# A change to a kernel

A Trainium2 kernel in raw Bass. Each change is traced through the code before it is run; then its result is given, and at the end why.

## The inputs

The reference program's inputs, by name, type and shape:

~~~text
x: float32 [16, 56, 256]
ctx_2048: float32 [16, 1500, 256]
L0_attn_w_qkv: float32 [768, 256]
L0_attn_w_out: float32 [256, 256]
L0_attn_w_c1: float32 [64, 256]
L0_attn_w_c2: float32 [1, 64]
L0_xattn_wq: float32 [256, 256]
L0_xattn_bq: float32 [256]
L0_xattn_wkv: float32 [512, 256]
L0_xattn_bkv: float32 [512]
L0_xattn_wp: float32 [256, 256]
L0_xattn_bp: float32 [256]
L0_ffn_gate_w: float32 [256, 8]
L0_ffn_gate_b: float32 [8]
L0_ffn_w1: float32 [8, 256, 1024]
L0_ffn_b1: float32 [8, 1024]
L0_ffn_w2: float32 [8, 1024, 256]
L0_ffn_b2: float32 [8, 256]
~~~

## The kernel

This version passes the check below. Parts that the changes do not touch are left out, as marked.

~~~python
from contextlib import ExitStack
import math
import numpy as np
import concourse.bass as bass
from concourse import mybir
ALU = mybir.AluOpType
ACT = mybir.ActivationFunctionType
AX = mybir.AxisListType
F32 = mybir.dt.float32
F32R = mybir.dt.float32r
BF16 = mybir.dt.bfloat16
F16 = mybir.dt.float16
U32 = mybir.dt.uint32
I32 = mybir.dt.int32
B, S, D = 16, 56, 256
M = 1500
H, DH = 16, 16
E, F = 8, 1024
P = 128
CH = D // P
SP = 64
TILES = B * SP // P
HG = P // DH
PD = 2 * DH
KS = 3 * PD
KA = KS + 2
PAIRS = H // 2
QW = 2 * S
VW = DH + 1
CHUNKS, MC = 3, 500
MT = 125
TPC = MC // MT
UNITS = 4 * CHUNKS
FT = F // P
A_STEPS = 15
GT = 2 * B * S // P + E - 1
REGION = B * S // P
XT = E * REGION + GT - 2 * B * S // P
DUMP = XT * P
ROUTE = 14
EARLY = 5
XW = D + 4
EPS = 1e-5
ROUND = 12582912.0
SHIFT = 4096.0
MASKED = -1e30
BANK_S = 0
BANK_T = 3
BANK_O = 5
BANK_KV = 6
XG_BANK, H_BANK = 0, 1
Y_BANKS = (6, 5)
BANK_A = 7
W_BANKS = ((BANK_S + 1, BANK_S + 2), (BANK_T, BANK_T + 1))
def decoder_layer(nc, x_tok, x_T, ctx_T, w_qkv_T, w_out_T, wq, bq_row, w_kv_T, bk_col, bv_row, wp, bp_row,
                  gate_w, gate_b_row, w1, b1, w2, b2, rope_cos, rope_sin, head_mask, pair_mask, causal, ident, iota_row, sel,
                  before, valid, dump, iota_tiles, out):
    with ExitStack() as ctx:
        def sb(name, shape, dt=F32):
            return ctx.enter_context(nc.sbuf_tensor(name, shape, dt))[:]
        def sem(name):
            return ctx.enter_context(nc.semaphore(name))
        ps = ctx.enter_context(nc.psum_tensor("ps", [P, 8, 512], F32))
# ... lines 64 to 72 left out
        before16 = sb("before16", [P, P], BF16)
        ones16 = sb("ones16", [P, P], BF16)
# ... lines 75 to 81 left out
        acc = x1_all
# ... lines 83 to 124 left out
        def sb(name, shape, dt=F32):
            return attention.enter_context(nc.sbuf_tensor(name, shape, dt))[:]
# ... lines 127 to 205 left out
        w_am = sm[:, 0:CH, 0:2]
        w_s = sm[:, CH:2 * CH, 0:2]
        w_rs = sm[:, 2 * CH:3 * CH, 0:2]
        attention.close()
        sb = whole
        w2_sb = sb("w2_sb", [P, E, FT, D])
        sb("to_keys", [P, 496])
        w1_sb = sb("w1_sb", [P, 2, CH, F])
        xg = sb("xg", [P, 2, XW])
        xgT = sb("xgT", [P, 2, CH, P])
        y_sb = sb("y_sb", [P, 2, D])
        sb("to_values", [P, 6392])
        b2_all = sb("b2_all", [P, E, D])
        hT = sb("hT", [P, 2, FT, P])
        g_b2 = sb("g_b2", [P, 4, D])
        kv_in = sem("kv_in")
        dec_in = sem("dec_in")
        small_in = sem("small_in")
        w_nat_in = sem("w_nat_in")
        x_in = sem("x_in")
        ctx_in = [sem(f"ctx_in{k}") for k in range(2)]
        out_done = sem("out_done")
        set_dve = sem("set_dve")
        set_pe = sem("set_pe")
        set_act = sem("set_act")
        set_pool = sem("set_pool")
        ctx_hi_done = sem("ctx_hi_done")
        ctx_lo_done = sem("ctx_lo_done")
        unit_done = sem("unit_done")
        k_hi_done = sem("k_hi_done")
        unit_out = sem("unit_out")
# ... lines 237 to 309 left out
        b_tx2_done = sem("b_tx2_done")
        b_x2T_done = sem("b_x2T_done")
        b_gate_done = sem("b_gate_done")
        b_lg_done = sem("b_lg_done")
        p_dve = sem("p_dve")
        p_pe = sem("p_pe")
        p_pool = sem("p_pool")
        count_early = sem("count_early")
        w2_in = sem("w2_in")
        w2_ahead = sem("w2_ahead")
        route = sem("route")
        w1_in = [sem(f"w1_in{i}") for i in range(2)]
        xs_zeroed = sem("xs_zeroed")
        sums_set = sem("sums_set")
        sums_last = sem("sums_last")
        tail_set = sem("tail_set")
        spare_zeroed = sem("spare_zeroed")
        scattered = sem("scattered")
        scattered_last = sem("scattered_last")
        xg_in = [sem(f"xg_in{i}") for i in range(2)]
        b1_in = sem("b1_in")
        b2_in = sem("b2_in")
        added = sem("added")
        gate_step = sem("gate_step")
        gate_done = sem("gate_done")
        row_read = sem("row_read")
        tx_done = sem("tx_done")
        xgT_done = sem("xgT_done")
        m1_done = sem("m1_done")
        b1_out = sem("b1_out")
        gelu_done = sem("gelu_done")
        m2_done = sem("m2_done")
        y_ready = sem("y_ready")
        sum_in = [sem(f"sum_in{q}") for q in range(TILES // 2)]
        f_mean = sem("f_mean")
# ... lines 345 to 349 left out
        k_dram = nc.dram_tensor("k_dram", (CH + 1, P, 2, MC), F16).ap()
        xs = nc.dram_tensor("xs", (DUMP + 2 * TILES * P, XW), F32).ap()
        sums = nc.dram_tensor("sums", ((TILES + 1) * P, D), F32).ap()
# ... lines 353 to 355 left out
        FOR_KV = [(wkv_raw, w_kv_T), (bk_sb[:], bk_col), (bv_b[:], bv_row)]
        FOR_DEC = [(wqkv_sb[:], w_qkv_T), (cos_sb[:], rope_cos), (sin_sb[:], rope_sin), (id32[:], ident),
                   (hmask[:], head_mask), (pmask[:], pair_mask), (causal_sb[:], causal), (wout_sb[:], w_out_T)]
        SMALL = [(bq_b[:], bq_row), (bp_b[:], bp_row), (gw_sb[:], gate_w),
                 (gb_b[:], gate_b_row), (sel_sb[:], sel), (before32, before), (valid_sb[:], valid),
                 (dump_sb[:], dump), (iota_t[:], iota_tiles), (iota8[:], iota_row)]
        KEYS, VALUES = (0, 1), (2, 3)
        FIRST_UNITS = {0: (1,), 2: (2,), 4: (3, 4), 9: (5, 6), 12: (7,), 13: (8,)}
        W_GRID, W_INT, W_SCALED = (2, 10), (6, 17), 17
        UNIT = ((0, 0), (0, 2), (0, 1), (0, 3), (1, 2), (1, 0), (2, 0), (1, 3), (1, 1), (2, 2), (2, 3), (2, 1))
        KEY_UNITS = [u for u in range(UNITS) if UNIT[u][1] in KEYS]
        C_FREE = (9 - UNITS, 0, 4)
        def home(k, t):
            return BANK_S if t == 0 and k in (2, 4, 6) else BANK_A
        def key_place(par, c, g):
            return g if g == 1 else 2 * ((par + c) % 2)
        def key_turn(b, c, g):
            n = CHUNKS * b + c
            return n if g == 1 else n // 2
        def unit_slots(slot):
            edges = [0, 1, 3, 4, 6, 7, 9, 10, UNITS]
            return list(range(edges[slot - 1], edges[slot]))
        B_SLOTS = {5: 1, 6: 2, 9: 3, 10: 4, 11: 5, 13: 6, 14: 7, 15: 8}
        B_TAILS = {2: 0, 9: 3}
        B_TAILS_BEHIND = {2: 1, 8: 2}
        B_SLOTS_LAST = {4: 1, 5: 2, 8: 4, 9: 5, 10: 6, 11: 7, 12: 8}
        B_TAILS_LAST = {2: 0, 6: 2, 7: 3}
        B_TAILS_BEHIND_LAST = {2: 1}
        A_AT = {s: s - 1 for s in range(1, 6)} | {8: 5, 9: 6, 10: 8} | {s: s - 2 for s in range(11, 2 + A_STEPS)}
        A_AT_ACT = {s: k for s, k in A_AT.items() if k not in (4, 9)} | {6: 4, 12: 9}
        A_AT_DVE = {s: k for s, k in A_AT.items() if k not in (5, 6, 8)} | {7: 5}
# ... lines 387 to 389 left out
        def _(dve):
            V = nc.vector
# ... lines 392 to 395 left out
            def weights_grid(n):
                a, shape = W_GRID[n], [P, CH, D]
                am, s, rs = w_am[:, :, n], w_s[:, :, n], w_rs[:, :, n]
                V.tensor_reduce(am, w_nat[n], AX.X, ALU.max, apply_absolute_value=True).then_inc(set_dve, 1)
                dve.wait_ge(set_dve, a + 1)
                V.tensor_scalar(s, am, 1.0 / 127.0, 1e-8, ALU.mult, ALU.max).then_inc(set_dve, 1)
                dve.wait_ge(set_dve, a + 2)
                V.reciprocal(rs, s).then_inc(set_dve, 1)
                dve.wait_ge(set_dve, a + 3)
                V.tensor_tensor(w_t[n], w_nat[n], rs.unsqueeze(2).to_broadcast(shape), ALU.mult).then_inc(set_dve, 1)
            def weights_int8(n):
                a = W_INT[n]
                dve.wait_ge(set_dve, a)
                V.tensor_scalar(w_t[n], w_t[n], ROUND, ROUND - 127.0, ALU.add, ALU.max).then_inc(set_dve, 1)
                dve.wait_ge(set_dve, a + 1)
                V.tensor_scalar(w_int[n], w_t[n], ROUND + 127.0, ROUND, ALU.min, ALU.subtract).then_inc(set_dve, 1)
                for c in range(CH):
                    V.tensor_scalar(w_diag[n][:, c], id32[:], w_s[:, c, n:n + 1], None, ALU.mult).then_inc(set_dve, 1)
            def ctx_hi_step(b, j, c, first=False):
                k = (CHUNKS * j + c) % 2
                dve.wait_ge(ctx_in[k], 8 * (CHUNKS * b + c - k) + 16)
                if not first:
                    dve.wait_ge(unit_done, UNITS * b + C_FREE[c])
                V.tensor_copy(ctx_hi[:, k], ctx_raw[:, k]).then_inc(ctx_hi_done, 1)
            def unit_step(b, par, u):
                c, g = UNIT[u]
                if g in KEYS:
                    i = key_place(par, c, g)
                    dve.wait_ge(unit_done, UNITS * b + u + 1)
                    dve.wait_ge(k_hi_done, len(KEY_UNITS) * b + KEY_UNITS.index(u) + 1)
                    V.scalar_tensor_tensor(k_two[:, i, 1], ps[:, BANK_KV, 0:MC], bk_sb[:, g:g + 1], k_two[:, i, 0],
                                           ALU.add, ALU.subtract).then_inc(unit_out, 1)
            def max_step(b, p):
                n = PAIRS * b + p + 1
                dve.wait_ge(s_done, n)
                V.tensor_reduce(negmax[0:QW], ps[0:QW, BANK_S:BANK_S + CHUNKS, 0:MC], AX.XY, ALU.max,
                                negate=True).then_inc(max_done, 1)
            def max_by_bank(b, p):
                for c in range(CHUNKS):
                    dve.wait_ge(s_part, CHUNKS * (p - 1) + c + 1)
                    V.tensor_reduce(neg_part[0:QW, c:c + 1], ps[0:QW, BANK_S + c, 0:MC], AX.X, ALU.max,
                                    negate=True).then_inc(max_part, 1)
                dve.wait_ge(max_part, CHUNKS * p)
                V.tensor_reduce(negmax[0:QW], neg_part[0:QW], AX.X, ALU.min).then_inc(max_done, 1)
                dve.wait_ge(row_done, PAIRS * b + p)
            def row_halves(b, p):
                n = PAIRS * b + p + 1
                dve.wait_ge(max_done, n)
                V.tensor_scalar(nm_row[0:QW, KS:KS + 1], negmax[0:QW], 1.0 / SHIFT, None, ALU.mult).then_inc(nm_hi_done, 1)
                dve.wait_ge(nm_hi_done, n)
                V.scalar_tensor_tensor(nm_row[0:QW, KS + 1:KA], negmax[0:QW], 1.0 / SHIFT, nm_row[0:QW, KS:KS + 1],
                                       ALU.mult, ALU.subtract).then_inc(nm_lo_done, 1)
            def o_step(t):
                dve.wait_ge(o_back_done, t + 1)
                o = ps[:, BANK_O, 0:H * VW].rearrange("p (h d) -> p h d", d=VW)
                V.reciprocal(rsum[:].unsqueeze(2), o[:, :, DH:VW]).then_inc(rsum_done, 1)
                dve.wait_ge(rsum_done, t + 1)
                V.tensor_tensor(o_all[:, t].rearrange("p (h d) -> p h d", h=H), o[:, :, 0:DH],
                                rsum[:].unsqueeze(2).to_broadcast([P, H, DH]), ALU.mult).then_inc(o_read, 1)
                dve.wait_ge(o_read, t + 1)
                V.tensor_tensor(o_all[:, t], o_all[:, t], bv_b[:], ALU.add).then_inc(o_done, 1)
# ... lines 457 to 522 left out
            def a_tail(k, t):
                if k == 4:
                    dve.wait_ge(a_masked, 2 * t + 2)
                    V.tensor_reduce(a_mx[:], a_s, AX.X, ALU.max).then_inc(a_max_done, 1)
                    dve.wait_ge(a_max_done, t + 1)
                    V.tensor_tensor(a_s, a_s, a_mx[:].unsqueeze(2).to_broadcast([P, H, SP]), ALU.subtract).then_inc(a_sub_done, 1)
            def first_shift(half):
                hs = slice(HG * half, HG * half + HG)
                dve.wait_ge(a_masked, half + 1)
                V.tensor_reduce(a_mx[:, hs], a_s[:, hs], AX.X, ALU.max).then_inc((h0_max, a_max_done)[half], 1)
                dve.wait_ge((h0_max, a_max_done)[half], 1)
                V.tensor_tensor(a_s[:, hs], a_s[:, hs], a_mx[:, hs].unsqueeze(2).to_broadcast([P, HG, SP]),
                                ALU.subtract).then_inc((h0_sub, a_sub_done)[half], 1)
# ... lines 536 to 545 left out
            def kbd_part(j):
                dve.wait_ge(a_qkT_done, 1)
                for g in range(CH):
                    V.tensor_tensor(a_kbd[:, j, g], a_qkT[:, CH + g, SP * j:SP * j + SP].unsqueeze(1).to_broadcast([P, HG, SP]),
                                    hmask[:].unsqueeze(2).to_broadcast([P, HG, SP]), ALU.mult).then_inc(a_kbd_done, 1)
            def b_step(k, t):
                if k == 2:
                    dve.wait_ge(b_p_done, t + 1)
                    V.scalar_tensor_tensor(b_y, ps[:, BANK_A, 0:D], b_s[:], swp_b[:], ALU.mult, ALU.mult).then_inc(b_sum, 1)
                elif k == 5:
                    dve.wait_ge(b_gate_done, t + 1)
                    V.tensor_tensor(lg_all[:, bass.ds(t, 1)].rearrange("p a e -> p (a e)"), ps[:, BANK_A, 0:E], gb_b[:],
                                    ALU.add).then_inc(b_lg_done, 1)
                    dve.wait_ge(b_x2_kept, t + 1)
                elif k == 6:
                    n = ROUTE * t
                    lg = lg_all[:, t]
                    dve.wait_ge(b_lg_done, t + 1)
                    V.max(r_top[:], lg).then_inc(route, 1)
                    dve.wait_ge(route, n + 1)
                    V.max_index(r_idx[:], r_top[:], lg).then_inc(route, 1)
                    if t > 0:
                        dve.wait_ge(p_pool, t)
                    V.tensor_tensor(r_gap[:], r_top[:, 1:2], r_top[:, 0:1], ALU.subtract).then_inc(route, 1)
                    dve.wait_ge(route, n + 2)
                    V.tensor_copy(r_idxf[:], r_idx[:]).then_inc(route, 1)
                    dve.wait_ge(route, n + 4)
                    for i in range(2):
                        V.tensor_scalar(r_sel[:, i], iota8[:], r_idxf[:, i:i + 1], valid_sb[:], ALU.is_equal, ALU.mult).then_inc(route, 1)
                    dve.wait_ge(route, n + 6)
                    V.tensor_tensor(oh16[:], r_sel[:, 0], r_sel[:, 1], ALU.add).then_inc(route, 1)
                    V.tensor_copy(rows_all[:, t, D + 2:D + 3], r_idxf[:, 0:1]).then_inc(route, 1)
                elif k == 7:
                    n = ROUTE * t
                    dve.wait_ge(p_pe, t + 1)
                    V.tensor_tensor(r_slots[:], ps[:, BANK_A, 0:E], base8[:], ALU.add).then_inc(route, 1)
                    dve.wait_ge(route, n + 9)
                    for i in range(2):
                        V.tensor_tensor(r_prod[:, i], r_sel[:, i], r_slots[:], ALU.mult).then_inc(route, 1)
                    dve.wait_ge(route, n + 11)
                    V.tensor_reduce(r_slot[:], r_prod[:], AX.X, ALU.add).then_inc(route, 1)
                    dve.wait_ge(route, n + 12)
                    V.tensor_tensor(slot_scatter[:, t], r_slot[:], dump_sb[:, t], ALU.add).then_inc(route, 1)
                elif k == 8:
                    if t < TILES - 1:
                        V.tensor_tensor(ohsum[:], ohsum[:], oh16[:], ALU.add).then_inc(route, 1)
                        dve.wait_ge(route, ROUTE * t + 14)
# ... lines 593 to 623 left out
            def row_tails():
                dve.wait_ge(set_pool, 16)
                V.tensor_reduce(p_back[:, 0:1], before16[:], AX.X, ALU.add).then_inc(tail_set, 1)
                dve.wait_ge(tail_set, 1)
                V.tensor_scalar(p_back[:, 1:2], p_back[:, 0:1], -1.0, float(P), ALU.mult, ALU.add).then_inc(tail_set, 1)
                V.tensor_scalar(p_back[:, 2:3], p_back[:, 0:1], -1.0, float((TILES + 1) * P - 1), ALU.mult, ALU.add).then_inc(tail_set, 1)
                dve.wait_ge(tail_set, 3)
                V.tensor_scalar(rows_all[:, :, D], iota_t[:, 0:TILES], float(P), p_back[:, 1:2], ALU.mult, ALU.add).then_inc(tail_set, 1)
                V.tensor_copy(rows_all[:, :, D + 3], zeros[:, 0:TILES]).then_inc(tail_set, 1)
            n = [0]
            def own(ins):
                ins.then_inc(p_dve, 1)
                n[0] += 1
            def settle():
                dve.wait_ge(p_dve, n[0])
            def ends_of(counts):
                src = counts
                for i, step in enumerate((1, 2, 4)):
                    own(V.tensor_tensor(scan_e[:, i % 2, 4:], scan_e[:, src, 4:], scan_e[:, src, 4 - step:4 + E - step], ALU.add))
                    settle()
                    src = i % 2
                return scan_e[:, src, 4:]
            def early_counts():
                dve.wait_ge(count_early, 1)
                own(V.tensor_scalar(n_full[:], ps[:, BANK_KV, 0:E], 1.0 / P, 0.5 / P - 0.5, ALU.mult, ALU.add))
                settle()
                own(V.tensor_scalar(scan_e[:, 2, 4:], n_full[:], ROUND, ROUND, ALU.add, ALU.subtract))
                settle()
                own(V.tensor_copy(n_full[:], scan_e[:, 2, 4:]))
                ends_of(2)
# ... lines 654 to 769 left out
            V.tensor_scalar(bq_b[:], bq_b[:], DH ** -0.5, None, ALU.mult).then_inc(set_dve, 1)
            V.tensor_scalar(base8[:], iota8[:], float(REGION * P), None, ALU.mult).then_inc(set_dve, 1)
            dve.wait_ge(set_dve, W_SCALED)
            unit_step(0, 0, 6)
# ... lines 774 to 788 left out
            def xgT_step(g):
                dve.wait_ge(tx_done, g + 1)
                if g < 2:
                    dve.wait_ge(st_done, CHUNKS * PAIRS * (B - 1))
                V.tensor_copy(xgT[:, g % 2], ps[:, XG_BANK, 0:D].rearrange("p (c n) -> p c n", c=CH)).then_inc(xgT_done, 1)
            def gate(g):
                row, q = xg[:, g % 2], g % 4
                one = slice(q, q + 1)
                if g == EARLY:
                    dve.wait_ge(p_dve, at["late tiles known"])
                V.scalar_tensor_tensor(g_num[:, one], row[:, D + 2:D + 3], e_sum[:, g:g + 1], row[:, D + 1:D + 2],
                                       ALU.is_equal, ALU.max).then_inc(gate_step, 1)
                V.tensor_scalar(g_den[:, one], row[:, D + 1:D + 2], 1.0, None, ALU.add).then_inc(gate_step, 1)
                V.tensor_scalar(g_spare[:, one], row[:, D:D + 1], 0.5, p_back[:, 2:3], ALU.is_lt, ALU.mult).then_inc(gate_step, 1)
                dve.wait_ge(gate_step, 5 * g + 3)
                V.scalar_tensor_tensor(g_token[:, one], row[:, D:D + 1], -1.0, g_spare[:, one], ALU.add, ALU.max).then_inc(row_read, 1)
                V.reciprocal(g_rec[:, one], g_den[:, one]).then_inc(gate_step, 1)
                dve.wait_ge(gate_step, 5 * g + 4)
                V.tensor_tensor(g_gate[:, one], g_num[:, one], g_rec[:, one], ALU.mult).then_inc(gate_step, 1)
            def y_step(g):
                q = g % 4
                e = dve.value_load(e_tab[0:1, g:g + 1], min_val=0, max_val=E - 1)
                if g == 0:
                    dve.wait_ge(b2_in, 16)
                dve.wait_ge(gate_step, 5 * g + 5)
                V.tensor_scalar(g_b2[:, q], b2_all[:, bass.ds(e, 1)].rearrange("p a n -> p (a n)"), g_gate[:, q:q + 1], None,
                                ALU.mult).then_inc(gate_done, 1)
                dve.wait_ge(gate_done, g + 1)
                dve.wait_ge(m2_done, g + 1)
                if g > 1:
                    dve.wait_ge(added, 16 * (g - 1))
                V.scalar_tensor_tensor(y_sb[:, g % 2], ps[:, Y_BANKS[g % 2], 0:D], g_gate[:, q:q + 1], g_b2[:, q],
                                       ALU.mult, ALU.add).then_inc(y_ready, 1)
            last = TILES - 1
            xgT_step(0)
# ... lines 824 to 834 left out
            gate(2)
            y_step(1)
            b_step(5, last)
            b_step(6, last)
            dve.wait_ge(p_pe, TILES + 1)
            b_step(7, last)
            xgT_step(3)
            gate(3)
            late_table()
            y_step(2)
            for g in range(3, GT):
                if g + 1 < GT:
                    xgT_step(g + 1)
                    gate(g + 1)
                y_step(g)
            def normalise(q):
                dve.wait_ge(f_rstd, q + 1)
                for t in (2 * q, 2 * q + 1):
                    V.tensor_scalar(o_all[:, t], acc[:, t], mv8[:, t, 0:1], sm[:, 5, t:t + 1],
                                    ALU.subtract, ALU.mult).then_inc(f_out[q], 1)
            for q in range(TILES // 2):
                two = slice(2 * q, 2 * q + 2)
                dve.wait_ge(sum_in[q], 16)
                for t in (2 * q, 2 * q + 1):
                    V.bn_stats(st8[:, t], acc[:, t]).then_inc(f_stat, 1)
                for t in (2 * q, 2 * q + 1):
                    dve.wait_ge(f_stat, 2 * q + t + 1)
                    V.bn_aggr(mv8[:, t], st8[:, t]).then_inc(f_stat, 1)
                dve.wait_ge(f_stat, 4 * q + 4)
                V.tensor_scalar(sm[:, 4, two], mv8[:, two, 1], EPS, None, ALU.add).then_inc(f_var, 1)
                if q % 2 == 0:
                    V.tensor_scalar(sm[:, 6, two], mv8[:, two, 0], -1.0, None, ALU.mult).then_inc(f_mean, 1)
                if q == 2:
                    normalise(1)
            normalise(3)
        @block.sync
        def _(sp):
            for dst, src in FOR_KV:
                sp.dma_start(dst, src[:]).then_inc(kv_in, 16)
            def load_x(t, first=False):
                if not first:
                    sp.wait_ge(a_y_done, t)
                sp.dma_start(a_x[:], x_tok[bass.ds(t, 1)].rearrange("a p n -> (a p) n")).then_inc(x_in, 16)
                sp.dma_start(a_xT[:], x_T[bass.ds(t, 1)].rearrange("a p c n -> (a p) c n")).then_inc(x_in, 16)
            def load_ctx(b, j, c, first=False):
                if not first:
                    sp.wait_ge(ctx_lo_done, CHUNKS * b + c - 1)
                sp.dma_start(ctx_raw[:, (CHUNKS * j + c) % 2], ctx_T[bass.ds(b, 1), c].rearrange("a p c n -> (a p) c n")).then_inc(ctx_in[(CHUNKS * j + c) % 2], 16)
            def keys(b, par, u):
                c, g = UNIT[u]
                i = key_place(par, c, g)
                sp.wait_ge(unit_out, UNITS * b + u + 1)
                sp.dma_start(k_dram[i], k_two[:, i]).then_inc(k_out[g], 16)
                sp.wait_ge(k_out[g], 16 * (CHUNKS * b + c + 1))
                for r, part in enumerate((0, 1, 0)):
                    sp.dma_start(k_st[PD * r:PD * r + PD, par, 4 * g:4 * g + 4, MC * c:MC * c + MC],
                                 k_dram[i, :, part].rearrange("(r d) n -> d r n", r=4)).then_inc(k_in[i], 16)
# ... lines 892 to 915 left out
            def clear(rows, done, it, q):
                sp.dma_start(rows[bass.ds(it, 1), :, 2 * q:2 * q + 2].rearrange("a p e n -> (a p) e n"),
                             zeros[:].unsqueeze(1).to_broadcast([P, 2, XW])).then_inc(done, 16)
            def keep_x2(t, kept):
                sp.wait_ge(b_x2_kept, kept)
                sp.dma_start(sums_tiles[bass.ds(t, 1)].rearrange("a p n -> (a p) n"),
                             acc[:, bass.ds(t, 1)].rearrange("p a n -> p (a n)")).then_inc(sums_set, 16)
            def two_batches(it, first=False, last=False):
                for j in range(2):
# ... lines 925 to 952 left out
            def load_w1(g):
                e = sp.value_load(e_tab[0:1, g:g + 1], min_val=0, max_val=E - 1)
                if g >= 2:
                    sp.wait_ge(m1_done, 2 * g - 2)
                sp.dma_start(w1_sb[:, g % 2], w1[bass.ds(e, 1)].rearrange("a p c n -> (a p) c n")).then_inc(w1_in[g % 2], 16)
            def load_xg(g):
                rows = bass.ds(sp.value_load(r_tab[0:1, g:g + 1], min_val=0, max_val=XT - 1), 1)
                if g >= 2:
                    sp.wait_ge(row_read, g - 1)
                sp.dma_start(xg[:, g % 2], xs_tiles[rows].rearrange("a p n -> (a p) n")).then_inc(xg_in[g % 2], 16)
            sp.wait_ge(st_done, CHUNKS * PAIRS * (B - 1))
            sp.wait_ge(p_dve, at["early tiles known"])
# ... lines 965 to 968 left out
            load_w1(1)
            sp.wait_ge(pv_done, PAIRS * (B - 1))
            sp.wait_ge(qbd_done, 2 * B)
            sp.dma_start(b2_all[:], b2.unsqueeze(0).to_broadcast([P, E, D])).then_inc(b2_in, 16)
            for g in range(2, EARLY):
                load_xg(g)
                load_w1(g)
            sp.wait_ge(b_x2_kept, TILES)
            sp.dma_start(sums_tiles[TILES - 1], acc[:, TILES - 1]).then_inc(sums_last, 16)
            sp.wait_ge(p_dve, at["late tiles known"])
            sp.wait_ge(spare_zeroed, 16)
            sp.wait_ge(scattered_last, 16 * 2)
            for g in range(EARLY, GT):
                load_xg(g)
                load_w1(g)
            sp.wait_ge(added, 16 * GT)
            for q in range(TILES // 2):
                sp.dma_start(acc[:, 2 * q:2 * q + 2], sums_tiles[2 * q:2 * q + 2].rearrange("t p n -> p t n")).then_inc(sum_in[q], 16)
            out_rows = out.rearrange("(t j) p n -> j p t n", j=2)
            for q in range(TILES // 2):
                two = slice(2 * q, 2 * q + 2)
                sp.wait_ge(f_out[q], 2)
                for j in range(2):
                    sp.dma_start(out_rows[j, :, two], o_all[SP * j:SP * j + S, two]).then_inc(out_done, 16)
            sp.wait_ge(out_done, 16 * TILES)
        @block.gpsimd
        def _(pool):
            nc.gpsimd.memset(ones[:], 1.0).then_inc(set_pool, 1)
            nc.gpsimd.memset(neg_half[:], -0.5).then_inc(set_pool, 1)
            nc.gpsimd.memset(a_vb[:], 0.0).then_inc(set_pool, 1)
            nc.gpsimd.memset(ones16[:], 1.0).then_inc(set_pool, 1)
            nc.gpsimd.memset(zeros[:], 0.0).then_inc(set_pool, 1)
            nc.gpsimd.memset(ohsum[:], 0.0).then_inc(set_pool, 1)
# ... lines 1002 to 1009 left out
            nc.gpsimd.memset(v_sb[:, 0, :, :, DH:VW], 1.0).then_inc(set_pool, 1)
            def ctx_lo_step(b, j, c, first=False):
                if not first:
                    pool.wait_ge(unit_done, UNITS * b + C_FREE[c])
                k = (CHUNKS * j + c) % 2
                pool.wait_ge(ctx_hi_done, CHUNKS * b + c + 1)
                for half in range(2):
                    for c2 in range(CH):
                        a = slice(MC // 2 * half, MC // 2 * half + MC // 2)
                        last = nc.gpsimd.tensor_tensor(ctx_lo[:, k, c2, a], ctx_raw[:, k, c2, a], ctx_hi[:, k, c2, a].bitcast(F32),
                                                       ALU.subtract)
                last.then_inc(ctx_lo_done, 1)
            def kbd_step(t, batches=(0, 1)):
                pool.wait_ge(a_qkT_done, t + 1)
                for g in range(CH):
                    for j in batches:
                        nc.gpsimd.tensor_tensor(
                            a_kbd[:, j, g],
                            a_qkT[:, CH + g, SP * j:SP * j + SP].unsqueeze(1).to_broadcast([P, HG, SP]),
                            hmask[:].unsqueeze(2).to_broadcast([P, HG, SP]), ALU.mult).then_inc(a_kbd_done, 1)
            def rstd_step(t):
                pool.wait_ge(a_ln, 3 * t + 3)
                nc.gpsimd.tensor_tensor(a_rstd[:], a_ve[:], neg_half[:, 0:1], ALU.pow).then_inc(a_rstd_done, 1)
            def b_rstd_step(t):
                pool.wait_ge(b_ln, 3 * t + 3)
                nc.gpsimd.tensor_tensor(b_rstd[:], b_ve[:], neg_half[:, 0:1], ALU.pow).then_inc(b_rstd_done, 1)
            def qbd_step(t, j, h, first=False):
                if j == 0:
                    pool.wait_ge(a_qlo_done, 2 * t + h + 1)
                if not first and h == 0:
                    pool.wait_ge(st_done, CHUNKS * PAIRS * (2 * t + j - 1))
                nc.gpsimd.tensor_tensor(
                    qbd[0:KS, j, 4 * h:4 * h + 4],
                    q_st[:, 4 * h:4 * h + 4, SP * j:SP * j + S].unsqueeze(2).to_broadcast([KS, 4, 2, S]),
                    pmask[:].unsqueeze(1).unsqueeze(3).to_broadcast([KS, 4, 2, S]), ALU.mult).then_inc(qbd_done, 1)
# ... lines 1045 to 1049 left out
            pool.wait_ge(small_in, 16 * len(SMALL))
            nc.gpsimd.tensor_copy(before16[:], before32).then_inc(set_pool, 1)
            ctx_lo_step(0, 0, 2)
            rstd_step(0)
# ... lines 1054 to 1060 left out
            def iteration(it, t_before):
                ctx_lo_step(2 * it + 1, 1, 1)
                if it > 1:
                    scatter(it - 2)
                if it > 0:
                    pool.wait_ge(b_oq_done, it)
                kbd_step(it + 1)
                ctx_lo_step(2 * it + 1, 1, 2)
                ctx_lo_step(2 * it + 2, 0, 0)
                if t_before is not None:
                    b_rstd_step(t_before)
                ctx_lo_step(2 * it + 2, 0, 1)
                rstd_step(it + 1)
                ctx_lo_step(2 * it + 2, 0, 2)
                qbd_step(it + 1, 0, 0)
                ctx_lo_step(2 * it + 3, 1, 0)
                qbd_step(it + 1, 0, 1)
                for h in range(2):
                    qbd_step(it + 1, 1, h)
            def scatter(t):
                pool.wait_ge(tail_set, 5)
                pool.wait_ge(route, ROUTE * t + 3)
                nc.gpsimd.tensor_tensor(rows_all[:, t, D + 1:D + 2], euler[:], r_gap[:], ALU.pow).then_inc(p_pool, 1)
                pool.wait_ge(xs_zeroed, 16 * 4 * min(t + 1, REGION))
                pool.wait_ge(route, ROUTE * t + 13)
                pool.wait_ge(p_pool, t + 1)
                pool.wait_ge(b_x2_kept, t + 1)
                for k in range(2):
                    nc.gpsimd.indirect_dma_start(
                        out=xs, out_offset=bass.IndirectOffsetOnAxis(ap=slot_scatter[:, t, k:k + 1], axis=0),
                        in_=rows_all[:, t], in_offset=None).then_inc(scattered if t < TILES - 1 else scattered_last, 16)
            def add(g):
                pool.wait_ge(row_read, g + 1)
                pool.wait_ge(y_ready, g + 1)
                if g > 0:
                    pool.wait_ge(added, 16 * g)
                nc.gpsimd.indirect_dma_start(
                    out=sums, out_offset=bass.IndirectOffsetOnAxis(ap=g_token[:, g % 4:g % 4 + 1], axis=0),
                    in_=y_sb[:, g % 2], in_offset=None, compute_op=ALU.add).then_inc(added, 16)
            iteration(0, None)
            for it in range(1, TILES - 1):
                iteration(it, it - 1)
            ctx_lo_step(B - 1, 1, 1)
            scatter(TILES - 3)
            pool.wait_ge(a_qlo_done, 2 * TILES)
            pool.wait_ge(a_x1_kept, TILES)
            for e in range(E // 2):
                nc.gpsimd.dma_start(w2_sb[:, e], w2[e]).then_inc(w2_ahead, 16)
            ctx_lo_step(B - 1, 1, 2)
            b_rstd_step(TILES - 2)
            scatter(TILES - 2)
            pool.wait_ge(sums_set, 16 * TILES)
            add(0)
            b_rstd_step(TILES - 1)
            add(1)
            scatter(TILES - 1)
            pool.wait_ge(sums_last, 16)
            for g in range(2, GT):
                add(g)
            for q in range(TILES // 2):
                two = slice(2 * q, 2 * q + 2)
                pool.wait_ge(f_var, q + 1)
                nc.gpsimd.tensor_tensor(sm[:, 5, two], sm[:, 4, two], neg_half[:, 0:2], ALU.pow).then_inc(f_rstd, 1)
        @block.scalar
        def _(act):
            def copy(dst, src):
                return nc.scalar.copy(dst, src)
            def weights_step(n):
                act.wait_ge(set_pe, 2 * n + 2)
                copy((wqqT, wpqT)[n][:], ps[:, W_BANKS[n][0]].bitcast(BF16)[:, 0:CH * D].rearrange("p (c n) -> p c n", c=CH)).then_inc(set_act, 1)
                act.wait_ge(set_pe, 2 * n + 3)
                copy((swq_b, swp_b)[n][:], ps[:, W_BANKS[n][1], 0:D]).then_inc(set_act, 1)
            def k_hi_step(b, u):
                c, g = UNIT[u]
                i = key_place(b % 2, c, g)
                if key_turn(b, c, g) > 0:
                    act.wait_ge(k_in[i], 48 * key_turn(b, c, g))
                act.wait_ge(unit_done, UNITS * b + u + 1)
                nc.scalar.activation(k_two[:, i, 0], ps[:, BANK_KV, 0:MC], ACT.Identity,
                                     bias=bk_sb[:, g:g + 1]).then_inc(k_hi_done, 1)
            def v_step(b, par, u):
                c, g = UNIT[u]
                m = TPC * c + 2 * (g - 2)
                act.wait_ge(unit_done, UNITS * b + u + 1)
                copy(v_sb[0:MT, par, m:m + 2, :, 0:DH],
                     ps[0:MT, BANK_KV].rearrange("p (t h d) -> p t h d", t=2, h=H)).then_inc(unit_out, 1)
            def units(b_next, par, us):
                for u in us:
                    if UNIT[u][1] in KEYS:
                        k_hi_step(b_next, u)
                    else:
                        v_step(b_next, par, u)
            def row_step(b, par, p):
                act.wait_ge(row_done, PAIRS * b + p + 1)
                copy(qbd[KS:KA, par, p].rearrange("p h s -> p (h s)"),
                     ps[KS:KA, BANK_T + CHUNKS * p % 2, TPC * QW:TPC * QW + S].bitcast(F16)).then_inc(row_out, 1)
            def exp_step(b, p, g):
                n = CHUNKS * p + g
                act.wait_ge(st_done, CHUNKS * PAIRS * b + n + 1)
                nc.scalar.activation(pT[0:MT, (PAIRS * b + p) % 3, TPC * g:TPC * g + TPC],
                                     ps[0:MT, BANK_T + n % 2, 0:TPC * QW].rearrange("p (t n) -> p t n", t=TPC),
                                     ACT.Exp).then_inc(exp_done, 1)
            def oT_step(b, half):
                act.wait_ge(pv_done, PAIRS * b + 4 * half + 4)
                copy(oT_sb[:, b % 2, 4 * half:4 * half + 4], ps[:, BANK_O, 0:4 * QW].rearrange("p (c n) -> p c n", c=4)).then_inc(oT_done, 1)
            def a_step(k, t):
                if k == 1:
                    act.wait_ge(a_v_done, t + 1)
                    for j in range(2):
                        for hp in range(2):
                            src = ps[SP * j:SP * j + SP, BANK_A, 0:D].rearrange("p (r h d) -> p r h d", r=PAIRS, h=2)
                            copy(a_vb[SP * hp:SP * hp + SP, :, j, DH * hp:DH * hp + DH], src[:, :, hp]).then_inc(a_vb_done, 1)
                elif k == 2:
                    act.wait_ge(a_tqk_done, t + 1)
                    copy(a_qkT, ps[:, home(k, t)].rearrange("p (c n) -> p c n", c=4)).then_inc(a_qkT_done, 1)
                elif k == 4:
                    act.wait_ge(a_sub_done, t + 1)
                    nc.scalar.activation(a_p, a_p, ACT.Exp).then_inc(a_exp_done, 1)
                elif k in (5, 6):
                    act.wait_ge(a_tp_done, 2 * t + k - 4)
                    copy(a_pT[:, 4 * (k - 5):4 * (k - 5) + 4], ps[:, home(k, t)].rearrange("p (c n) -> p c n", c=4)).then_inc(a_pT_done, 1)
                elif k == 8:
                    act.wait_ge(a_to_done, t + 1)
                    copy(a_oT, ps[:, BANK_A, 0:D].rearrange("p (c n) -> p c n", c=CH)).then_inc(a_oT_done, 1)
                elif k == 9:
                    act.wait_ge(a_x1_done, t + 1)
                    copy(x1_all[:, bass.ds(t, 1)].rearrange("p a n -> p (a n)"), a_x1).then_inc(a_x1_kept, 1)
                elif k == 11:
                    act.wait_ge(a_txq_done, t + 1)
                    copy(a_xqT[:], ps[:, BANK_A].bitcast(BF16)[:, 0:D].rearrange("p (c n) -> p c n", c=CH)).then_inc(a_xqT_done, 1)
                elif k in (13, 14):
                    h = k - 13
                    act.wait_ge(a_tq_done, 2 * t + h + 1)
                    copy(q_st[:, 4 * h:4 * h + 4], ps[0:KS, BANK_A].rearrange("p (r n) -> p r n", r=4)).then_inc(a_qhi_done, 1)
            def b_step(k, t):
                if k == 1:
                    act.wait_ge(b_toq_done, t + 1)
                    copy(b_oqT, ps[:, BANK_A].bitcast(BF16)[:, 0:D].rearrange("p (c n) -> p c n", c=CH)).then_inc(b_oqT_done, 1)
                elif k == 4:
                    act.wait_ge(b_tx2_done, t + 1)
                    copy(b_x2T, ps[:, BANK_A, 0:D].rearrange("p (c n) -> p c n", c=CH)).then_inc(b_x2T_done, 1)
                    copy(acc[:, bass.ds(t, 1)].rearrange("p a n -> p (a n)"), b_x2).then_inc(b_x2_kept, 1)
            def first_exp(half):
                hs = slice(HG * half, HG * half + HG)
                p = a_p.rearrange("p (h s) -> p h s", h=H)[:, hs]
                act.wait_ge((h0_sub, a_sub_done)[half], 1)
                nc.scalar.activation(p, p, ACT.Exp).then_inc((h0_exp, a_exp_done)[half], 1)
            def batch(b, j, t_next, units_on, t_before):
                for slot in range(1, PAIRS + 1):
# ... lines 1210 to 1232 left out
                    if even:
                        units(b + 1, 1 - j, us[1:])
            act.wait_ge(set_pool, 2)
            nc.scalar.activation(warm[:], neg_half[:, 0:1], ACT.Exp)
            act.wait_ge(kv_in, 16 * len(FOR_KV))
            units(0, 0, (0,))
            for k in range(A_STEPS):
# ... lines 1240 to 1250 left out
            weights_step(1)
            copy(b1_col[:].rearrange("p e f -> p (e f)"), ps[:, W_BANKS[1][1], D:D + E * FT]).then_inc(b1_out, 1)
            units(0, 0, (9,))
            batch(0, 0, 1, True, None)
# ... lines 1255 to 1261 left out
            oT_step(B - 1, 1)
            act.wait_ge(b1_out, 1)
            nc.scalar.activation(warm[:], b1_col[:, 0, 0:1], ACT.Gelu_apprx_tanh)
            def gelu_half(g, i):
                par = g % 2
                if i == 0:
                    act.wait_ge(p_dve, at["early tiles known"] if g < EARLY else at["late tiles known"])
                e = act.value_load(e_tab[0:1, g:g + 1], min_val=0, max_val=E - 1)
                if g >= 2:
                    act.wait_ge(m2_done, g - 1)
                act.wait_ge(m1_done, 2 * g + i + 1)
                for q in range(4):
                    last = nc.scalar.activation(hT[:, par, 4 * i + q], ps[:, H_BANK + 2 * par + i, P * q:P * q + P],
                                                ACT.Gelu_apprx_tanh,
                                                bias=b1_col[:, bass.ds(e, 1), 4 * i + q:4 * i + q + 1].rearrange("p a n -> p (a n)"))
                last.then_inc(gelu_done, 1)
            gelu_half(0, 0)
            gelu_half(0, 1)
            b_step(1, TILES - 1)
            gelu_half(1, 0)
            gelu_half(1, 1)
            b_step(4, TILES - 1)
            for g in range(2, GT):
                gelu_half(g, 0)
                gelu_half(g, 1)
            for q in (0, 2):
                act.wait_ge(f_mean, q // 2 + 1)
                act.wait_ge(f_rstd, q + 1)
                for t in (2 * q, 2 * q + 1):
                    nc.scalar.activation(o_all[:, t], acc[:, t], ACT.Identity, bias=sm[:, 6, t:t + 1]).then_inc(f_centre, 1)
                for t in (2 * q, 2 * q + 1):
                    act.wait_ge(f_centre, t + 1 - q)
                    nc.scalar.activation(o_all[:, t], o_all[:, t], ACT.Copy, scale=sm[:, 5, t:t + 1]).then_inc(f_out[q], 1)
        @block.tensor
        def _(pe):
            mm = nc.tensor.matmul
            def transpose(dst, src, n):
                return nc.tensor.transpose(dst, src, (id16 if src.dtype == BF16 else id32)[0:n, 0:n])
            def weights_step(n):
# ... lines 1301 to 1310 left out
                if n == 1:
                    pe.wait_ge(b1_in, 16)
                    transpose(ps[:, W_BANKS[1][1], D:D + E * FT], b1_nat[:], E * FT)
                mm(ps[:, W_BANKS[n][1], 0:D], ones[:], w_diag[n].rearrange("p c n -> p (c n)"), start=True, stop=True).then_inc(set_pe, 1)
            SPLIT = ((0, 0), (0, 1), (1, 0))
            def unit(b, j, u, first=False):
# ... lines 1317 to 1322 left out
                if g < 2:
                    for i, (x, w) in enumerate(SPLIT):
                        for k in range(CH):
                            last = mm(ps[:, BANK_KV, 0:MC], ws[w][:, k, P * g:P * g + P], cs[x][:, place, k, :],
                                      start=(i == 0 and k == 0), stop=(i == 2 and k == CH - 1))
                else:
# ... lines 1329 to 1360 left out
            def shift_row(b, p):
                pe.wait_ge(nm_lo_done, PAIRS * b + p + 1)
                if not (isinstance(b, int) and b == 0 and p == 0):
                    pe.wait_ge(exp_done, CHUNKS * (PAIRS * b + p) - 1)
                nc.tensor.transpose(ps[0:KA, BANK_T + CHUNKS * p % 2, TPC * QW:TPC * QW + S].bitcast(F16), nm_row[0:QW],
                                    id_f16[0:QW]).then_inc(row_done, 1)
# ... lines 1367 to 1398 left out
            def o_back(t):
                pe.wait_ge(oT_done, 4 * t + 4)
                for h in range(H):
                    for j in range(2):
                        last = mm(ps[SP * j:SP * j + S, BANK_O, VW * h:VW * h + VW], oT_sb[:, j, h // 2, S * (h % 2):S * (h % 2) + S],
                                  sel_sb[:, 0:VW], start=True, stop=True)
                last.then_inc(o_back_done, 1)
            def a_step(k, t, first=False):
                A = ps[:, home(k, t)]
# ... lines 1408 to 1481 left out
            def b_step(k, t, beside=False):
                A = ps[:, BANK_A]
                if k == 1:
                    if beside:
                        pe.wait_ge(a_masked, 2 * t + 6)
                    elif t == TILES - 1:
                        pe.wait_ge(p_dve, at["early tiles known"])
                    pe.wait_ge(b_oq_done, t + 1)
                    for c in range(CH):
                        last = transpose(A.bitcast(BF16)[:, P * c:P * c + P], b_oq[:, P * c:P * c + P], P)
                    last.then_inc(b_toq_done, 1)
                elif k == 2:
                    if beside:
                        pe.wait_ge(a_masked, 2 * t + 6)
                    pe.wait_ge(b_oqT_done, t + 1)
                    for c in range(CH):
                        last = mm(A[:, 0:D], b_oqT[:, c], wpqT[:, c], start=(c == 0), stop=(c == CH - 1))
                    last.then_inc(b_p_done, 1)
                elif k == 4:
                    if beside:
                        pe.wait_ge(a_oT_done, t + 3)
                    pe.wait_ge(b_x2_done, t + 1)
                    for c in range(CH):
                        last = transpose(A[:, P * c:P * c + P], b_x2[:, P * c:P * c + P], P)
                    last.then_inc(b_tx2_done, 1)
                elif k == 5:
                    if beside:
                        pe.wait_ge(a_y_done, t + 3)
                    pe.wait_ge(b_x2T_done, t + 1)
                    for c in range(CH):
                        last = mm(A[:, 0:E], b_x2T[:, c], gw_sb[:, c], start=(c == 0), stop=(c == CH - 1))
                    last.then_inc(b_gate_done, 1)
                elif k == 7:
                    if beside:
                        pe.wait_ge(a_q1_done, t + 3)
                    pe.wait_ge(route, ROUTE * t + 7)
                    last = mm(A[:, 0:E], before16[:], oh16[:], start=True, stop=(t == 0))
                    if t > 0:
                        last = mm(A[:, 0:E], ones16[:], ohsum[:], start=False, stop=True)
                    last.then_inc(p_pe, 1)
            def b_over(k, t):
                if k in (1, 2, 4, 5):
                    pe.wait_ge({1: b_oqT_done, 2: b_sum, 4: b_x2T_done, 5: b_lg_done}[k], 3 * t + 1 if k == 2 else t + 1)
                elif k == 7:
                    pe.wait_ge(route, ROUTE * t + 9)
            def batch(b, j, t_next, units_on, t_before):
                for slot in range(1, PAIRS + 1):
# ... lines 1529 to 1557 left out
                    else:
# ... lines 1559 to 1567 left out
                        if t_next is None and PAIRS * j + slot == 11:
                            mm(ps[:, BANK_KV, 0:E], ones16[:], oh16[:], start=True, stop=False)
                            mm(ps[:, BANK_KV, 0:E], ones16[:], ohsum[:], start=False, stop=True).then_inc(count_early, 1)
                    scores_T(b, j, p, 2)
            pe.wait_ge(set_dve, 2)
# ... lines 1573 to 1597 left out
            def expert_of(g):
                return pe.value_load(e_tab[0:1, g:g + 1], min_val=0, max_val=E - 1)
            def tx(g):
                if g == 0:
                    pe.wait_ge(max_done, PAIRS * B)
                pe.wait_ge(xg_in[g % 2], 16 * (g // 2 + 1))
                if g > 0:
                    pe.wait_ge(xgT_done, g)
                for c in range(CH):
                    last = transpose(ps[:, XG_BANK, P * c:P * c + P], xg[:, g % 2, P * c:P * c + P], P)
                last.then_inc(tx_done, 1)
# ... lines 1609 to 1621 left out
            def m1(g):
                m1_half(g, 0)
                m1_half(g, 1)
            def m2(g):
                if g == 0:
                    pe.wait_ge(w2_ahead, 16 * (E // 2))
                    pe.wait_ge(w2_in, 16 * (E - E // 2))
                elif g == 1:
                    pe.wait_ge(o_read, TILES)
                e = expert_of(g)
                if g >= 2:
                    pe.wait_ge(y_ready, g - 1)
                for f in range(FT):
                    if f % 4 == 0:
                        pe.wait_ge(gelu_done, 2 * g + f // 4 + 1)
                    last = mm(ps[:, Y_BANKS[g % 2], 0:D], hT[:, g % 2, f],
                              w2_sb[:, bass.ds(e, 1), f].rearrange("p a n -> p (a n)"), start=(f == 0), stop=(f == FT - 1))
                last.then_inc(m2_done, 1)
# ... lines 1640 to 1656 left out
            b_step(5, last_tile)
            m1_half(2, 1)
            b_step(7, last_tile)
            mm(ps[:, BANK_A, E:2 * E], ones16[:], oh16[:], start=True, stop=False)
            mm(ps[:, BANK_A, E:2 * E], ones16[:], ohsum[:], start=False, stop=True).then_inc(p_pe, 1)
            tx(3)
            m2(2)
            m1(3)
            tx(4)
            m2(3)
            m1(4)
            pe.wait_ge(p_dve, at["late tiles known"])
            for g in range(EARLY, GT):
                tx(g)
                m2(g - 1)
                m1(g)
            m2(GT - 1)
def dump_rows():
    row, tile, choice = np.ogrid[0:P, 0:TILES, 0:2]
    return np.where(row % SP < S, 0, DUMP + (choice * TILES + tile) * P + row).astype(np.float32)
def tables():
    pos = (np.arange(P) % SP).astype(np.float32)
    inv = (1.0 / 10000.0 ** (np.arange(0, DH, 2, dtype=np.float32) / DH)).astype(np.float32)
    freqs = np.outer(pos, inv).astype(np.float32)
    emb = np.concatenate([freqs, freqs], axis=-1)
    cos, sin = np.cos(emb).astype(np.float32), np.sin(emb).astype(np.float32)
    sin_pair = np.stack([-sin[:, 0::2], sin[:, 1::2]], axis=1)
    head = (np.arange(P)[:, None] // DH == np.arange(HG)[None, :]).astype(np.float32) * np.float32(DH ** -0.5)
    pair = (np.arange(KS)[:, None] % PD // DH == np.arange(2)[None, :]).astype(np.float32)
    causal = np.where(np.arange(SP)[None, :] <= (np.arange(P) % SP)[:, None], 0.0, MASKED).astype(np.float32)
    return {"rope_cos": cos, "rope_sin": np.ascontiguousarray(sin_pair), "head_mask": head, "pair_mask": pair, "causal": causal,
            "ident": np.eye(P, dtype=np.float32), "sel": np.tile(np.eye(32, dtype=np.float32), (P // 32, 1)),
            "before": np.triu(np.ones((P, P), np.float32), 1),
            "valid": (np.arange(P) % SP < S).astype(np.float32).reshape(P, 1), "dump": dump_rows(),
            "iota_tiles": np.ascontiguousarray(np.broadcast_to(np.arange(GT, dtype=np.float32), (P, GT))),
            "iota_row": np.ascontiguousarray(np.broadcast_to(np.arange(E, dtype=np.float32), (P, E)))}
def kernel(x, ctx_2048, L0_attn_w_qkv, L0_attn_w_out, L0_attn_w_c1, L0_attn_w_c2, L0_xattn_wq, L0_xattn_bq,
# ... lines 1694 to 1697 left out
    def halves(a):
        return a.reshape(-1, P, a.shape[-1]).transpose(1, 0, 2)
    def rows(v):
        return np.broadcast_to(v.reshape(1, -1), (P, v.size))
# ... lines 1702 to 1720 left out
    args = {k: nc.dram_tensor(k, v.shape, mybir.dt.from_np(v.dtype), kind="ExternalInput").ap() for k, v in arrays.items()}
    out = nc.dram_tensor("out", (B, S, D), F32, kind="ExternalOutput").ap()
# ... lines 1723 to 1726 left out
~~~

## The check

Each version is built for the chip and then run in the instruction-level simulator with its race detector on. The run must end, and the outputs must be finite and agree with the reference within bounds. A version can fail by a data race, a semaphore race, a deadlock, NaN or inf, wrong values, a read of memory that it has not written, or a refusal by the build. The simulator fills memory that was never written with NaN and refuses most reads of bytes that still belong to an earlier tile.

## Change 1, to the kernel above

~~~diff
--- before.py
+++ after.py
@@ -218,6 +218,8 @@
         b2_all = sb("b2_all", [P, E, D])
         hT = sb("hT", [P, 2, FT, P])
         g_b2 = sb("g_b2", [P, 4, D])
+        token_row = sb("token_row", [P, P])
+        token_hot = sb("token_hot", [P, TILES, P])
         kv_in = sem("kv_in")
         dec_in = sem("dec_in")
         small_in = sem("small_in")
@@ -322,6 +324,11 @@
         xs_zeroed = sem("xs_zeroed")
         sums_set = sem("sums_set")
         sums_last = sem("sums_last")
+        row_made = sem("row_made")
+        row_kept = sem("row_kept")
+        hot_made = sem("hot_made")
+        hot_done = sem("hot_done")
+        f_sum = sem("f_sum")
         tail_set = sem("tail_set")
         spare_zeroed = sem("spare_zeroed")
         scattered = sem("scattered")
@@ -847,6 +854,11 @@
                     xgT_step(g + 1)
                     gate(g + 1)
                 y_step(g)
+                if g == GT - 2:
+                    dve.wait_ge(row_kept, 1)
+                    for t in range(TILES):
+                        V.tensor_scalar(token_hot[:, t], token_row[:], float(P * t + 1), xg[:, (GT - 1) % 2, D:D + 1],
+                                        ALU.add, ALU.is_equal).then_inc(hot_made, 1)
             def normalise(q):
                 dve.wait_ge(f_rstd, q + 1)
                 for t in (2 * q, 2 * q + 1):
@@ -855,6 +867,10 @@
             for q in range(TILES // 2):
                 two = slice(2 * q, 2 * q + 2)
                 dve.wait_ge(sum_in[q], 16)
+                dve.wait_ge(hot_done, 2 * q + 2)
+                V.tensor_tensor(acc[:, two], ps[:, H_BANK + q].rearrange("p (t n) -> p t n", t=2), acc[:, two],
+                                ALU.add).then_inc(f_sum, 1)
+                dve.wait_ge(f_sum, q + 1)
                 for t in (2 * q, 2 * q + 1):
                     V.bn_stats(st8[:, t], acc[:, t]).then_inc(f_stat, 1)
                 for t in (2 * q, 2 * q + 1):
@@ -981,7 +997,7 @@
             for g in range(EARLY, GT):
                 load_xg(g)
                 load_w1(g)
-            sp.wait_ge(added, 16 * GT)
+            sp.wait_ge(added, 16 * (GT - 1))
             for q in range(TILES // 2):
                 sp.dma_start(acc[:, 2 * q:2 * q + 2], sums_tiles[2 * q:2 * q + 2].rearrange("t p n -> p t n")).then_inc(sum_in[q], 16)
             out_rows = out.rearrange("(t j) p n -> j p t n", j=2)
@@ -1102,11 +1118,11 @@
                 iteration(it, it - 1)
             ctx_lo_step(B - 1, 1, 1)
             scatter(TILES - 3)
+            ctx_lo_step(B - 1, 1, 2)
             pool.wait_ge(a_qlo_done, 2 * TILES)
             pool.wait_ge(a_x1_kept, TILES)
             for e in range(E // 2):
                 nc.gpsimd.dma_start(w2_sb[:, e], w2[e]).then_inc(w2_ahead, 16)
-            ctx_lo_step(B - 1, 1, 2)
             b_rstd_step(TILES - 2)
             scatter(TILES - 2)
             pool.wait_ge(sums_set, 16 * TILES)
@@ -1115,7 +1131,7 @@
             add(1)
             scatter(TILES - 1)
             pool.wait_ge(sums_last, 16)
-            for g in range(2, GT):
+            for g in range(2, GT - 1):
                 add(g)
             for q in range(TILES // 2):
                 two = slice(2 * q, 2 * q + 2)
@@ -1282,6 +1298,9 @@
             gelu_half(1, 1)
             b_step(4, TILES - 1)
             for g in range(2, GT):
+                if g == EARLY:
+                    act.wait_ge(row_made, 1)
+                    copy(token_row[:], ps[:, BANK_O, 0:P]).then_inc(row_kept, 1)
                 gelu_half(g, 0)
                 gelu_half(g, 1)
             for q in (0, 2):
@@ -1669,8 +1688,16 @@
             for g in range(EARLY, GT):
                 tx(g)
                 m2(g - 1)
+                if g == EARLY:
+                    pe.wait_ge(y_ready, EARLY - 1)
+                mm(ps[:, BANK_O, 0:P], ones16[:], before16[:], start=True, stop=True).then_inc(row_made, 1)
                 m1(g)
             m2(GT - 1)
+            pe.wait_ge(y_ready, GT)
+            for t in range(TILES):
+                pe.wait_ge(hot_made, t + 1)
+                mm(ps[:, H_BANK + t // 2, D * (t % 2):D * (t % 2) + D], token_hot[:, t], y_sb[:, (GT - 1) % 2],
+                   start=True, stop=True).then_inc(hot_done, 1)
 def dump_rows():
     row, tile, choice = np.ogrid[0:P, 0:TILES, 0:2]
     return np.where(row % SP < S, 0, DUMP + (choice * TILES + tile) * P + row).astype(np.float32)
~~~

### Trace

1. The diff, hunk by hunk.
 - SBUF: `token_row` [P, P] and `token_hot` [P, TILES, P], fp32, after `g_b2`: 512 + 4096 = 4608 bytes per partition.
 - Semaphores: `row_made`, `row_kept`, `hot_made`, `hot_done`, `f_sum`.
 - DVE: after `y_step(GT - 2)`, eight `tensor_scalar` writes of `token_hot`, reading `token_row` and `xg[:, 0, D:D+1]`.
 - DVE: in the final loop, `acc[:, two]` gains PSUM banks `H_BANK + q`.
 - SP: waits `added` at 16 * (GT - 1).
 - Pool: `ctx_lo_step(B - 1, 1, 2)` moves ahead of the w2 DMAs.
 - Pool: the loop of `add(g)` stops at GT - 2.
 - ACT: at g == EARLY, a copy from bank 5 (`BANK_O`) to `token_row`.
 - PE: in the loop, a wait on `y_ready`, a matmul into bank 5 columns 0:128, and after `m2(GT - 1)` eight matmuls into banks 1 to 4.

2. Constants. TILES = 16*64/128 = 8. GT = 2*16*56/128 + 8 - 1 = 21. EARLY = 5. `Y_BANKS = (6, 5)`, so even g uses bank 6 and odd g uses bank 5. `BANK_O = 5` is the same bank as `Y_BANKS[1]`.

3. Space. Parts of the SBUF list are left out, so the total cannot be formed; the growth is 4.5 KiB. No printed line shows a refusal. The number of semaphores also cannot be counted, and five more are added to it.

4. The token arithmetic. `ones16.T @ before16` gives, in every row, the column sums of a strict upper triangle, so column j holds j. `token_row + (P*t + 1)` equals P*t + j + 1. `row_tails` writes column D as `P*t + p_back[:, 1]`, with p_back1 = 128 - (127 - p) = p + 1. The codes agree, so `token_hot[r, t, j]` is 1 exactly where row r carries token P*t + j. Counts up to 127 are exact in fp32 accumulation. As `lhsT`, `token_hot[:, t]` contracts over rows, and `y_sb[:, 0]` is [128, 256]; shapes fit. The operands are fp32 on both sides.

5. Do the two `start=True` matmuls of one H bank hurt each other? t = 0 writes columns 0:256 of bank 1 and t = 1 writes 256:512. The Trainium skill's PSUM page states that the first matmul's flag clears bits and not data, and neither group accumulates later. Both results stand.

6. Are banks 1 to 4 free by then? `pe.wait_ge(y_ready, GT)` follows `m2(20)`, which waits `gelu_done` 42, so the last reads of the H banks by `gelu_half(20, 1)` are over. `y_ready` 21 also means `y_sb[:, 0]` for g = 20 is written. Closed by those two waits.

7. The DVE block at g = 19. `xgT_step(20)` and `gate(20)` ran just before `y_step(19)`; `xgT_step(20)` waits `tx_done` 21, and `tx(20)` waits for `xg_in[0]`, so column D is loaded. `load_xg(20)` is the last load, so nothing overwrites that half of `xg`. `row_kept` 1 covers `token_row`. The scalar pair (immediate, [P, 1] pointer) is a legal form used elsewhere in the kernel.

8. Counts after dropping `add(20)`. `y_step(20)` waits `added` 16*19 = 304, met by add(0) to add(18). SP waits 320, met by add(0) to add(19). The final `tensor_tensor` takes one input from PSUM and one from SBUF, which the PSUM page allows, and `hot_done` 2q + 2 covers both halves of bank 1 + q. `f_sum` q + 1 orders `bn_stats` behind it.

9. The Pool move. `ctx_lo_step(15, 1, 2)` waits `unit_done` 12*15 + 4 = 184 and `ctx_hi_done` 48. What now stands behind it is the issue of four w2 DMAs, whose printed waiter is `m2(0)` on `w2_ahead`, after the batches. No printed wait that feeds `unit_done` depends on `w2_ahead`. Some of `unit` and `batch` is left out. No cycle appears.

10. The first trip of the PE loop, g = 5. `tx(5)`, then `m2(4)` into bank 6. The `if` holds only `pe.wait_ge(y_ready, EARLY - 1)`, value 4: y_step(0) to y_step(3) are done, so bank 5, last written by `m2(3)`, has been read. DVE can reach `y_step(3)`, since `xgT_step(4)` needs only `tx(4)` and `m2(3)` has been issued. Then the row matmul writes bank 5 columns 0:128 and sets `row_made` to 1. ACT copies it before `gelu_half(5, 0)`. The next `m2(5)` into bank 5 waits `gelu_done` 11, which comes from an ACT instruction behind the copy in that engine's strict FIFO. This trip is safe.

11. Is the row matmul also confined to g == EARLY? Its line `mm(ps[:, BANK_O, 0:P], ones16[:], before16[:], ...)` is at the indentation of the `if`, not of its body. It therefore runs for every g from 5 to 20, sixteen times, and the wait only for g = 5.

12. The second trip, g = 6. `tx(6)` waits `xgT_done` 6. `m2(5)` writes `ps[:, Y_BANKS[1], 0:D]`, bank 5 columns 0:256, and increments `m2_done` to 6. PE goes on without any wait to the row matmul, which writes bank 5 columns 0:128 again. On DVE, `y_step(5)` waits `m2_done` 6 and then reads `ps[:, 5, 0:D]`, incrementing `y_ready` to 6. Does anything hold the row matmul until `y_ready` is 6? The strongest wait on `y_ready` before it is `m2(5)`'s value 4. `xgT_done` 6 comes from `xgT_step(5)`, which precedes `y_step(4)` on DVE. `gelu_done` says nothing of `y_step(5)`. The DVE read and the PE write are ordered by nothing.

13. Consequences. The DVE read itself cannot start before `m2(5)` completes, and the row matmul is the next PE instruction, so the two meet in one bank and the same quadrants; the PSUM page names this pairing as a collision error. If the write lands first, columns 0:128 of y hold 0 to 127 in place of the expert's output, so values would be wrong too.

14. Other trips. At g = 7, `m2(6)` waits `y_ready` 5, so the row write into bank 5 is still unordered with `y_step(5)`. At g = 20 `m2(19)` fills bank 5 and the row matmul again follows with no wait.

15. Weighing. Steps 10 to 12 leave one fault independent of schedule: from g = 6 the PE write of bank 5 has no order against `y_step`'s read. The race detector should meet it during the run, before outputs could be compared for the wrong values of step 13. Space and semaphore limits stay unverified but have no sign of trouble. The forecast is a data race on PSUM bank 5.

Verdict before the run: it fails with a data race (chance of passing: 3 in 100).

### Result

The version failed with a data race.

~~~text
PsumBankConflict: PSUM bank conflict (core 0): DVE READ(ps) and the earlier PE WRITE(ps) both use PSUM bank 5, partitions 0-31, and nothing orders them: the earlier instruction is PE instruction #7762 and engine DVE is only synchronized with PE instructions through #7761.
Prior Instruction I-18412 :  PE Matmult out=[dt.float32@ps_set+2560:[[4096, 128], [1, 128]]] in=[dt.bfloat16@before16_set:[[128, 128], [1, 128]], dt.bfloat16@ones16_set:[[128, 128], [1, 128]]] start_tensor_calc=True stop_tensor_calc=True tile_size=(128, 128) tile_position=(0, 0)  update:S[row_made]++1
Current Instruction I-2510 : DVE TensorScalarPtr wait:S[added]>=64 out=[dt.float32@y_sb_set+256:[[512, 128], [1, 256]]] in=[dt.float32@ps_set+2560:[[4096, 128], [1, 256]], dt.float32@g_gate_set+1:[[4, 128], [1, 1]], dt.float32@g_b2_set+256:[[1024, 128], [1, 256]]] op0=AluOpType.mult reverse0=False op1=AluOpType.add reverse1=False apply_transpose=False is_tensor_scalar_addr=False is_scalar_tensor_tensor=True is_tensor_tensor_scan=False negate_second_output=False  update:S[y_ready]++1
~~~

## Trying a fix

Step 11 (with 12) found this fault. PE instruction #7762 is the row matmul updating `row_made`; DVE knows PE only through #7761. The DVE wait `added` >= 64 and `g_gate_set+1` identify `y_step(5)`, reading bank 5. The matmul must run at `g == EARLY` only, behind its wait.

~~~diff
--- before.py
+++ after.py
@@ -1691,5 +1691,5 @@
                 if g == EARLY:
                     pe.wait_ge(y_ready, EARLY - 1)
-                mm(ps[:, BANK_O, 0:P], ones16[:], before16[:], start=True, stop=True).then_inc(row_made, 1)
+                    mm(ps[:, BANK_O, 0:P], ones16[:], before16[:], start=True, stop=True).then_inc(row_made, 1)
                 m1(g)
             m2(GT - 1)
~~~

The row matmul now runs once, behind `y_ready` 4. The ACT copy reads bank 5 before `gelu_half(5, 0)`, and `m2(5)` waits for `gelu_done` 11, so no later write meets an unordered read. `row_made` reaches 1, all that its one waiter needs. The remaining risk is a fault that the race hid: likely the reuse of attention memory by `token_row` and `token_hot`, whose earlier owners are not printed, or the moved Pool step. Chance of passing: 87 in 100.

The patched version passed the check.

The run confirms that the patched version passes the whole check; it was not run on a chip. The patch cures the fault: the fifteen surplus matmuls are gone, and no wait is added. It gives up no part of the change, whose row is needed once. The forecast's reuse of attention memory was a guess at left-out lines, and the check met no fault there. The moved Pool step passed only together with the rest.

## Why change 1 failed

The rule is the PSUM page's in the Trainium skill: a TensorE write and a VectorE read on one bank and quadrant at once raise `PSUM_COLLISION`. Before the change, only `m2(g)` for odd g wrote bank 5 in this loop, and its wait for `y_ready` g - 1 covered `y_step(g - 2)`, the bank's last reader. A chip would be harmed (not run): a collision, or the row overwriting expert output before it is read.

The trace in hindsight. The forecast before the first run was right. Step 11 decided it by reading the indentation, and step 12 found the pair reported. Step 13 words one thing wrongly: "columns 0:128 of y hold 0 to 127". The PSUM columns would hold those numbers; `y_sb` would hold them times `g_gate` plus `g_b2`. Steps 3 and 9 rested partly on left-out lines; the patched version keeps the same buffers and the same Pool order, so its pass settles those doubts for the check.

To carry over. When an instruction is added after a guarded wait inside a loop, check by its indentation on which trips it runs, and for each trip who last read the PSUM bank that it writes, above all when two names share one bank number.
